# A change to a kernel

A Trainium2 kernel in raw Bass. Each change is traced through the code before it is run; then its result is given, and at the end why.

## The inputs

The reference program's inputs, by name, type and shape:

~~~text
x: float32 [2500, 256]
src: int32 [80000]
dst: int32 [80000]
L0_gnn_W_l: float32 [256, 256]
L0_gnn_W_r: float32 [256, 256]
L0_gnn_b_r: float32 [256]
L0_mix_Wq: float32 [256, 256]
L0_mix_bq: float32 [256]
L0_mix_Wk: float32 [256, 256]
L0_mix_bk: float32 [256]
L0_mix_Wv: float32 [256, 256]
L0_mix_bv: float32 [256]
L0_mix_Wo: float32 [256, 256]
L0_mix_bo: float32 [256]
L0_mix_W1: float32 [256, 1024]
L0_mix_b1: float32 [1024]
L0_mix_W2: float32 [1024, 256]
L0_mix_b2: float32 [256]
L0_mix_ln1_g: float32 [256]
L0_mix_ln1_b: float32 [256]
L0_mix_ln2_g: float32 [256]
L0_mix_ln2_b: float32 [256]
L0_ffn_attention_mask: float32 [8, 1, 1, 512]
L0_ffn_wr: float32 [256, 1]
L0_ffn_br: float32 [1]
L0_ffn_w1: float32 [256, 1024]
L0_ffn_b1: float32 [1024]
L0_ffn_w2: float32 [1024, 256]
L0_ffn_b2: float32 [256]
~~~

## The kernel

This version passes the check below. Parts that the changes do not touch are left out, as marked.

~~~python
import concourse.bass as bass
from concourse import mybir
from contextlib import ExitStack
P = 128
N = 2500
D = 256
DK = D // P
H = 1024
HK = H // P
HEADS = 8
DH = D // HEADS
HPC = P // DH
E = 80000
NT = -(-N // P)
LAST = N - (NT - 1) * P
ET = E // P
W = 4
WPB = P // W
NW = NT * WPB
WG = 5
GW = NW // WG
TPW = 2
RUN = TPW * P
ER = 64
KEYS = W * NT
WPU = 4
UPB = WPB // WPU
TPU = WPU * TPW
TPH = TPU // 2
OH = 4
EP = 125
EK = E // ER // EP
EPS = 1e-5
LO = 2.0 ** 11
KEEP = int(0.5 * N) - 1
NS = -(-KEEP // (2 * P))
SLOTS = 2 * P * NS
ROWS = ["bk", "bv", "bo", "g1", "c1", "b2", "g2", "c2", "bg", "wr", "fb2"]
CW = P + HPC
class Tile:
    def __init__(self, n, j=None):
        self.n, self.j, self.par = n, j, n % 2
        self.i = n if j is None else j * 2 + n
        self.half = n // 2 if j is None else j + n // 2
    def back(self, k):
        return Tile(self.n - k, self.j)
    def real(self):
        return self.j is not None or 0 <= self.n < NT
    def done(self, per=1):
        if self.j is None:
            return per * max(0, min(self.n + 1, NT))
        return self.i * per + per
def steps(eng, total, body):
    for n in range(5):
        body(Tile(n))
    with eng.Fori(0, 7) as j:
        body(Tile(5, j))
        body(Tile(6, j))
    for n in range(19, total):
        body(Tile(n))
def wait(eng, sem, value):
    if not isinstance(value, int) or value > 0:
        eng.wait_ge(sem, value)
def wait_apart(eng, sem, value, met):
    if not isinstance(value, int):
        value = eng.snap(eng.to_reg(value))
    eng.wait_ge(*met)
    eng.wait_ge(sem, value)
class Chain:
    def __init__(self, eng, sem, per, tile=0):
        self.eng, self.sem, self.per, self.base, self.n = eng, sem, per, tile * per, 0
    def __call__(self, ins, met=None):
        self.n += 1
        assert self.n <= self.per
        ins.then_inc(self.sem, 1)
        if met:
            wait_apart(self.eng, self.sem, self.base + self.n, met)
        else:
            self.eng.wait_ge(self.sem, self.base + self.n)
def gps_layer(nc, x, src, dst, w_l, w_r, w_q, w_k, w_v, w_o, w_1, w_2, f_1, f_2, rows, cols, out,
              xq_d, xg_d, w_d, xb_d):
    f32, f16, i32 = mybir.dt.float32, mybir.dt.float16, mybir.dt.int32
    ALU, ACT = mybir.AluOpType, mybir.ActivationFunctionType
    V, G, A, T = nc.vector, nc.gpsimd, nc.scalar, nc.tensor
    NR = len(ROWS)
    ctx = ExitStack()
    with ctx:
        def sb(name, shape, dt=f32):
            return ctx.enter_context(nc.sbuf_tensor(name, shape, dt))
        def over(held, at, shape, dt=f32):
            size, n = {f32: 4, i32: 4, f16: 2}[dt], 1
            for k in shape[1:]:
                n *= k
            end = at + -(-n * size // 4)
            v = held[0:shape[0], at:end].bitcast(dt)[:, 0:n] if dt != f32 else held[0:shape[0], at:end]
            if len(shape) == 3:
                v = v.rearrange("p (a b) -> p a b", a=shape[1])
            if len(shape) == 4:
                v = v.rearrange("p (a b c) -> p a b c", a=shape[1], b=shape[2])
            return v, end
        def sem(name):
            return ctx.enter_context(nc.semaphore(name))
# ... lines 103 to 108 left out
        wo = sb("wo", [P, DK, D])
        wl = sb("wl", [P, DK, D])
        wrr = sb("wrr", [P, DK, D])
        w1 = sb("w1", [P, DK, H])
        w2 = sb("w2", [P, HK, D])
        f1 = sb("f1", [P, DK, H])
        f2 = sb("f2", [P, HK, D])
# ... lines 116 to 120 left out
        later = sb("later", [P, P])
        iota = sb("iota", [P, P, TPH], f16)
# ... lines 123 to 131 left out
        adj_m = sb("adj", [P, NT * P])
        adj = adj_m[:, :].bitcast(f16).rearrange("p (u c d) -> p u c d", u=2, c=NT)
        dlast, at = over(adj_m, 0, [EP, EK, ER], i32)
        e_d, at = over(adj_m, at, [GW, WG, RUN], i32)
        passed, at = over(e_m, 0, [EP, EK, NW], f16)
        e_a, at = over(e_m, 0, [GW, WG, RUN], i32)
        e_b, at = over(e_m, at, [GW, WG, RUN], i32)
        e_c, at = over(e_m, at, [GW, WG, RUN], i32)
# ... lines 140 to 149 left out
        oh_s, at = over(oh_m, 0, [P, OH, 2, P * TPH], f16)
        oh_k, at = over(oh_m, at, [P, OH, 2, KEYS * TPH], f16)
# ... lines 152 to 162 left out
        xs, at = over(hid_m, 0, [P, 2, D])
        lo32, at = over(hid_m, at, [P, D])
        xt_s, at = over(hid_m, at, [P, 2, D])
        qp_s, at = over(hid_m, at, [P, 2, D])
        kb, at = over(oh_m, 0, [P, D])
        kmin, at = over(oh_m, at, [P, D])
        kexp, at = over(oh_m, at, [P, D])
        qb, at = over(oh_m, at, [P, D])
        qmin, at = over(oh_m, at, [P, D])
        qexp, at = over(oh_m, at, [P, D])
        kphi, at = over(oh_m, at, [P, 2, D])
        vv, at = over(oh_m, at, [P, 2, DK, P + 1])
        io_m = sb("io", [P, 6 * D])
        wkv, at = over(io_m, 0, [P, DK, 2 * D])
        wq, at = over(io_m, at, [P, DK, D])
        ksum = sb("ksum", [P, DK])
        kvm = sb("kvm", [P, DK, CW])
        qs, at = over(io_m, 0, [P, 2, D])
        xts, at = over(io_m, at, [P, 2, D])
        xin, at = over(io_m, at, [P, 2, D])
# ... lines 183 to 193 left out
        ht, at = over(hid_m, 0, [P, HK, P])
# ... lines 195 to 205 left out
        wall = sb("wall", [P, NT])
        xn16_m = xn16[:, :, :].rearrange("p c f -> p (c f)").bitcast(f32)
        wrow, at = over(xn16_m, 0, [P, N])
        beats, at = over(xn16_m, at, [P, 2, NT * P], f16)
        scrap, _ = over(e_m, 0, [P, 2, N], f16)
        tok = sb("tok", [P, NT, 2], f16)
        places, at = over(adj_m, 0, [P, SLOTS], f16)
        oh_r, at = over(adj_m, at, [P, 2, SLOTS], f16)
        ahead = sb("ahead", [P, NT])
        n_later = sb("n_later", [P, NT])
        rank = sb("rank", [P, NT])
        stok = sb("stok", [P, 2 * NS, 2])
        sid = sb("sid", [P, 2 * NS], i32)
        gx2, _ = over(acc_m, 0, [P, 2 * NS, 2 * D])
        x2t, at = over(e_m, 0, [P, DK, 2 * P])
        gt, at = over(e_m, at, [P, 2, HK * 2 * P])
        gt = gt.rearrange("p u (m t) -> p u m t", m=HK)
        yo, at = over(hid_m, 0, [P, 2, D])
        ws = sb("ws", [P, 2, 2])
        wt = sb("wt", [NT, P])
        bank = [ctx.enter_context(nc.psum_tensor(f"bank{i}", [P, 512], f32)) for i in range(8)]
        pT, pKV, pQ, pAcc = bank[0:2], bank[2:4], bank[4:6], bank[6:8]
        pW, pG, pX, pN, pH, pY = bank[0:2], bank[2], bank[3], bank[4], bank[5:7], bank[7]
        pS, pK = (bank[0], bank[1], bank[6]), (bank[2], bank[3], bank[7])
        pF, pR = bank[0:2] + bank[5:7], (bank[7], bank[2])
        names = """const rows_in cols_in wkv_in wq_in w_in dst_in pad vset eset epass cnt idx gat
            var rstd ln xs_ready xn_ready x16 x16c xT xTc KV kvb kc kmin kexp kphi Q qb qmin qexp
            qphi acc kvm cov flag etr ecol tot blkc oh win Aev agg num att atc aggr aggn T1 T1c OG
            og ogc ve1 r1 x1c x1p x1 gxb T2 T2c W1 rel W2 y1 ln2c ve2 r2 z1 x2c x2 ve3 r3 ln3c
            xn2 wsum w base wt wtc wd wrow tail beats beaten rank ohr sids sidc wsc ybj ranked picked T3 T3c F1 gel F2 yoc yo
            sx ssrc sdst sg soh smm sc sacc""".split()
        s = {n: sem("s_" + n) for n in names}
        s_x = [sem(f"s_xload{i}") for i in range(4)]
        s_st = [sem(f"s_xtstore{i}") for i in range(2)]
        s_sq = [sem(f"s_qstore{i}") for i in range(2)]
        s_q = [sem(f"s_qload{i}") for i in range(2)]
# ... lines 242 to 247 left out
        CH = NT // 4
        x_t = x[0:(NT - 1) * P, :].rearrange("(c p) f -> p c f", p=P)
        dst_r = dst.rearrange("(t e) -> t e", e=ER)
        src_r = src.rearrange("(t e) -> t e", e=ER)
        src_c = src.rearrange("(n a) -> n a", a=1)
        dst_c = dst.rearrange("(n a) -> n a", a=1)
        NCONST = 27
        VSET = 15
        block = ctx.enter_context(nc.Block())
        @block.sync
        def _(sp):
            sp.dma_start(dlast[:, :, :], dst.rearrange("(p k e) -> p k e", p=EP, e=ER)).then_inc(s["dst_in"], 16)
            for i in range(4):
                n = min(CH * (i + 1), NT - 1)
                sp.dma_start(xn[:, CH * i:n, :], x_t[:, CH * i:n, :]).then_inc(s_x[i], 16)
            sp.wait_ge(s["pad"], 1)
            sp.dma_start(xn[0:LAST, NT - 1, :], x[N - LAST:N, :]).then_inc(s_x[3], 16)
            for w_sb, w_in in ((wo, w_o), (wl, w_l), (wrr, w_r), (w1, w_1), (w2, w_2), (f1, f_1), (f2, f_2)):
                sp.dma_start(w_sb[:, :, :], w_in.rearrange("(k p) n -> p k n", p=P)).then_inc(s["w_in"], 16)
            def store(st):
                t = st.back(1)
                if t.real():
                    sp.wait_ge(s["xTc"], t.done())
                    sp.dma_start(xq_d[t.i, :, 0:D], xt_s[:, t.par, :]).then_inc(s_st[t.par], 16)
                t = st.back(3)
                if t.real():
                    sp.wait_ge(s["qphi"], t.done())
                    sp.dma_start(xq_d[t.i, :, D:2 * D], qp_s[:, t.par, :]).then_inc(s_sq[t.par], 16)
            steps(sp, NT + 3, store)
            for u in range(2):
                sp.wait_ge(s_st[u], 16 * NT // 2)
                sp.wait_ge(s_sq[u], 16 * NT // 2)
            sp.wait_ge(s["flag"], 1)
            fast = sp.value_load(flag[0:1, 0:1], min_val=0, max_val=1)
            with sp.If(fast == 0):
# ... lines 283 to 288 left out
            def load_store(st):
                t = st.back(-1)
                def q_of(t):
                    if t.real():
                        wait(sp, s["num"], t.back(2).done())
                        sp.dma_start(qs[:, t.par, :], xq_d[t.i, :, D:2 * D]).then_inc(s_q[t.par], 16)
                if st.j is None and st.n == 0:
# ... lines 296 to 307 left out
                if t3.real():
                    pair = (xb[:, t3.par, :], xb[:, t3.par, D:2 * D])
                    wait_apart(sp, s["base"], t3.done(), (s["flag"], 1))
                    sp.dma_start(xb_d[bass.ds(t3.i * P, P), :], pair[0]).then_inc(s_bs[t3.par], 16)
                    if t3.j is None and t3.n == NT - 1:
# ... lines 313 to 315 left out
            steps(sp, NT + 3, load_store)
            sp.wait_ge(s["wtc"], 1)
            sp.dma_start(w_d.rearrange("(c p) -> c p", p=P), wt[:, :]).then_inc(s["wd"], 16)
            sp.wait_ge(s["wd"], 16)
            sp.wait_ge(s["agg"], NT)
            sp.dma_start(wrow, w_d[0:N].partition_broadcast(P)).then_inc(s["wrow"], 16)
            sp.wait_ge(s["w_in"], 16 * 7)
            for u in range(2):
                sp.wait_ge(s_bs[u], 16 * NT // 2)
                sp.wait_ge(s_os[u], 16 * NT // 2)
                sp.wait_ge(s_sc[u], 16 * NS)
        @block.gpsimd
        def _(pool):
            link = Chain(pool, s["const"], NCONST)
            G.iota(win0[:, :], pattern=[[W, NW]], base=0, channel_multiplier=0,
                   allow_small_or_imprecise_dtypes=True).then_inc(s["eset"], 1)
            G.iota(key0[:, :], pattern=[[-KEYS * GW, WG]], base=0, channel_multiplier=-KEYS,
                   allow_small_or_imprecise_dtypes=True).then_inc(s["eset"], 1)
            G.memset(one16[:, :], 1.0).then_inc(s["eset"], 1)
            link(G.memset(minus_half[:, :], -0.5))
# ... lines 336 to 359 left out
                        allow_small_or_imprecise_dtypes=True))
            link(G.iota(tok[:, :, 1], pattern=[[1, NT]], base=0, channel_multiplier=0,
                        allow_small_or_imprecise_dtypes=True))
            link(G.iota(n_later[:, :], pattern=[[-P, NT]], base=N - 1, channel_multiplier=-1,
                        allow_small_or_imprecise_dtypes=True))
            link(G.memset(ahead[:, :], 0.0))
            for h in range(HPC):
                r = slice(h * DH, (h + 1) * DH)
                link(G.memset(same_head[r, r], 1.0))
                link(G.memset(head_of[r, h:h + 1], 1.0))
            link(G.memset(acc[:, :, :], 0.0))
            link(G.memset(dacc[:, :], 0.0))
            pool.wait_ge(s["rows_in"], 16)
            link(G.tensor_tensor(cgb[:, :], row["bg"], row["c2"], ALU.add))
            assert link.n == link.per
            with pool.Fori(0, NT) as t:
# ... lines 376 to 381 left out
                c16(G.tensor_tensor(lo32[:, :], xt, hi, ALU.subtract), met=(s["var"], 1))
                G.tensor_tensor(lo, lo32[:, :], scale_lo[:, :].broadcast_to([P, D]), ALU.mult).then_inc(s["x16"], 1)
            pool.wait_ge(s["flag"], 1)
            fast = pool.value_load(flag[0:1, 0:1], min_val=0, max_val=1)
# ... lines 386 to 391 left out
            def norm_tail(st):
                t1, t2, t3 = st.back(1), st.back(2), st.back(3)
                if t3.real():
                    pool.wait_ge(s["ve3"], t3.done())
                    G.tensor_tensor(rs[:, 2:3], ves[:, 2:3], minus_half[:, 0:1], ALU.pow).then_inc(s["r3"], 1)
                    wait_apart(pool, s["xn2"], t3.done(), (s["flag"], 1))
                    G.tensor_tensor(xb[:, t3.par, D:2 * D], x2[:, :], xb[:, t3.par, 0:D], ALU.add).then_inc(s["base"], 1)
                if t1.real():
                    pool.wait_ge(s["ve1"], t1.done())
# ... lines 401 to 404 left out
                    pool.wait_ge(s["x1c"], t1.done())
                    G.tensor_tensor(x1a[:, :], x1a[:, :], row["g1"], ALU.mult).then_inc(s["x1p"], 1)
                    pool.wait_ge(s["x1p"], t1.done())
                    wait(pool, s["T2"], t1.back(2).done())
                    wait(pool, s["ve2"], t1.back(2).done())
                    G.tensor_tensor(x1[:, t1.par, :], x1a[:, :], row["c1"], ALU.add).then_inc(s["x1"], 1)
                if t2.real():
                    pool.wait_ge(s["ve2"], t2.done())
                    G.tensor_tensor(rs[:, 1:2], ves[:, 1:2], minus_half[:, 0:1], ALU.pow).then_inc(s["r2"], 1)
                    pool.wait_ge(s["z1"], t2.done())
                    G.tensor_tensor(z1[:, :], z1[:, :], row["g2"], ALU.mult).then_inc(s["x2c"], 1)
                    pool.wait_ge(s["x2c"], t2.done())
                    wait(pool, s["w"], t2.back(1).done())
                    wait(pool, s["base"], t2.back(1).done())
                    G.tensor_tensor(x2[:, :], z1[:, :], gxb[:, t2.par, :], ALU.add).then_inc(s["x2"], 1)
            pool.wait_ge(s["const"], NCONST)
            steps(pool, NT + 3, norm_tail)
            pool.wait_ge(s["agg"], NT)
            pool.wait_ge(s["num"], NT)
            G.iota(places[:, :], pattern=[[1, SLOTS]], base=0, channel_multiplier=0,
                   allow_small_or_imprecise_dtypes=True).then_inc(s["tail"], 1)
            pool.wait_ge(s["sids"], 1)
            pool.wait_ge(s["aggr"], NT)
            for u in range(2):
                pool.wait_ge(s_bs[u], 16 * NT // 2)
            for c in range(2 * NS):
                G.indirect_dma_start(gx2[:, c, :], None, xb_d[:, :],
                                     bass.IndirectOffsetOnAxis(ap=sid[:, c:c + 1], axis=0)).then_inc(s_gx[c // 2], 16)
            for u in range(2):
                pool.wait_ge(s_os[u], 16 * NT // 2)
            for c in range(2 * NS):
                r = min(P, KEEP - c * P)
                pool.wait_ge(s["yo"], c + 1)
                G.indirect_dma_start(out[:, :], bass.IndirectOffsetOnAxis(ap=sid[0:r, c:c + 1], axis=0),
                                     yo[0:r, c % 2, :], None).then_inc(s_sc[c % 2], 16)
        @block.scalar
        def _(act):
# ... lines 442 to 447 left out
            def qkv(st):
                t = st.back(1)
                if t.real():
                    act.wait_ge(s["xT"], t.done())
                    wait(act, s["Q"], t.back(2).done())
                    if t.j is not None or t.n >= 2:
                        act.wait_ge(s_st[t.par], t.half * 16)
                    A.activation(xt_s[:, t.par, :], pT[t.par][:, 0:D], ACT.Copy).then_inc(s["xTc"], 1)
                t = st.back(2)
                if t.real():
                    act.wait_ge(s["Q"], t.done())
                    wait(act, s["qphi"], t.back(1).done())
                    for m in range(DK):
                        i = A.activation(qb[:, m * P:(m + 1) * P], pQ[t.par][:, m * P:(m + 1) * P], ACT.Identity,
                                         bias=bq[:, m:m + 1])
                    i.then_inc(s["qb"], 1)
                    act.wait_ge(s["kmin"], t.done())
                    wait(act, s["kphi"], t.back(1).done())
                    A.activation(kexp[:, :], kmin[:, :], ACT.Exp).then_inc(s["kexp"], 1)
                    act.wait_ge(s["qmin"], t.done())
                    A.activation(qexp[:, :], qmin[:, :], ACT.Exp).then_inc(s["qexp"], 1)
            steps(act, NT + 2, qkv)
            def adj_out(a, w):
                act.wait_ge(s["win"], a.i * UPB + w + 1)
                if w == 0:
                    wait(act, s["num"], a.back(2).done())
                A.activation(adj[:, a.par, :, w * WPU * W:(w + 1) * WPU * W],
                             pW[w % 2][:, 0:WPU * KEYS].rearrange("p (d c) -> p c d", c=NT), ACT.Copy).then_inc(s["Aev"], 1)
# ... lines 476 to 484 left out
                def relu(half):
                    act.wait_ge(s["W1"], t2.i * 2 + half + 1)
                    for m in range(half * HK // 2, (half + 1) * HK // 2):
                        i = A.activation(ht[:, m, :], pH[half][:, (m % 4) * P:(m % 4 + 1) * P], ACT.Relu,
                                         bias=b1c[:, m:m + 1])
                    i.then_inc(s["rel"], 1)
# ... lines 491 to 499 left out
                if a.real():
                    adj_out(a, 2)
                if a.real():
                    for w in range(3, UPB):
                        adj_out(a, w)
            steps(act, NT + 2, mix)
            for c in range(NT):
                r = min(P, N - c * P)
                act.wait_ge(s["beats"], c + 1)
                wait(act, s["beaten"], c - 1)
                A.activation(scrap[0:r, c % 2, 0:N - c * P],
                             beats[0:r, c % 2, c * P:N], ACT.Copy, accum_out=ahead[0:r, c:c + 1]).then_inc(s["beaten"], 1)
            for q in range(NS):
                act.wait_ge(s["T3"], q + 1)
                A.activation(x2t[:, :, :].rearrange("p k q -> p (k q)"), pX[:, :], ACT.Copy).then_inc(s["T3c"], 1)
                for m in range(HK):
                    if m % 2 == 0:
                        act.wait_ge(s["F1"], q * HK // 2 + m // 2 + 1)
                    if m == 0:
                        wait(act, s["F2"], (q - 1) * 2)
                    i = A.activation(gt[:, q % 2, m, :], pF[m // 2][:, m % 2 * 2 * P:(m % 2 + 1) * 2 * P],
                                     ACT.Gelu_apprx_tanh, bias=fb1c[:, m:m + 1])
                    if m % 2 == 1:
                        i.then_inc(s["gel"], 1)
        @block.vector
        def _(dve):
# ... lines 526 to 533 left out
            for q in range(4):
# ... lines 535 to 544 left out
                if q == 0:
                    dve.wait_ge(s["cnt"], 1)
                    V.tensor_scalar(gidx[:, :], pT[0][0:GW, 0:WG], float((E - RUN) // ER), None,
                                    ALU.min).then_inc(s["idx"], 1)
            dve.wait_ge(s["rstd"], 1)
            e_f = [e[:, :, :].bitcast(f32) for e in (e_a, e_b, e_c, e_d)]
            def sources():
                dve.wait_ge(s["gat"], 16 * 2 * WG)
                link(V.tensor_scalar(e_c[:, :, :], e_a[:, :, :], 7, None, ALU.logical_shift_right))
                link(V.tensor_scalar(e_d[:, :, :], e_a[:, :, :], P - 1, None, ALU.bitwise_and))
            def edge_keys():
                link(V.tensor_copy(e_f[0], e_d[:, :, :]))
                for g in range(WG):
                    i = V.tensor_scalar(e_f[3][:, g, :], e_b[:, g, :], float(NT), key0[:, g:g + 1], ALU.mult, ALU.add)
                link(i)
            def count_found():
                link(V.tensor_tensor(e_f[3], e_f[3], e_c[:, :, :], ALU.add))
                link(V.tensor_scalar(e_f[1], e_f[3], 0.0, None, ALU.is_ge))
                V.scalar_tensor_tensor(out=e_f[2].rearrange("p a b -> p (a b)"),
                                       in0=e_f[3].rearrange("p a b -> p (a b)"), scalar=float(KEYS),
                                       in1=e_f[1].rearrange("p a b -> p (a b)"),
                                       op0=ALU.is_lt, op1=ALU.mult, accum_out=cov[:, :]).then_inc(s["cov"], 1)
            edge_work = {4: sources, NT: edge_keys, NT + 1: count_found}
            def qkv(st):
                if st.real():
                    t = st
                    xt = xn[:, bass.ds(t.i, 1), :].rearrange("p a f -> p (a f)")
                    m = mv[:, bass.ds(t.i, 1), 0:1].rearrange("p a f -> p (a f)")
                    r = rstd[:, bass.ds(t.i, 1)]
                    wait(dve, s["xT"], t.back(2).done())
                    V.tensor_scalar(xs[:, t.par, :], xt, m, r, ALU.subtract, ALU.mult).then_inc(s["xs_ready"], 1)
                    V.tensor_scalar(xt, xt, m, r, ALU.subtract, ALU.mult).then_inc(s["xn_ready"], 1)
                    if t.j is None and t.n == 0:
                        dve.wait_ge(s["rows_in"], 16)
                    if t.j is None and t.n == 2:
                        dve.wait_ge(s["rstd"], 2)
                t = st.back(3)
                if t.real():
                    dve.wait_ge(s["kexp"], t.done())
                    wait(dve, s["acc"], t.back(2).done())
                    V.scalar_tensor_tensor(out=kphi[:, t.par, :], in0=kb[:, :], scalar=0.0, in1=kexp[:, :],
                                           op0=ALU.max, op1=ALU.add).then_inc(s["kphi"], 1)
                    dve.wait_ge(s["qexp"], t.done())
                    if t.j is not None or t.n >= 2:
                        dve.wait_ge(s_sq[t.par], t.half * 16)
                    V.scalar_tensor_tensor(out=qp_s[:, t.par, :], in0=qb[:, :], scalar=0.0, in1=qexp[:, :],
                                           op0=ALU.max, op1=ALU.add).then_inc(s["qphi"], 1)
                t = st.back(2)
                if t.real():
                    dve.wait_ge(s["KV"], t.done())
                    wait(dve, s["kphi"], t.back(1).done())
                    V.tensor_tensor(kb[:, :], pKV[t.par][:, 0:D], row["bk"], ALU.add).then_inc(s["kc"], 1)
                    wait(dve, s["acc"], t.back(2).done())
                    V.tensor_tensor(vv[:, t.par, :, 0:P], pKV[t.par][:, D:2 * D].rearrange("p (k f) -> p k f", k=DK),
                                    row["bv"].rearrange("p (k f) -> p k f", k=DK), ALU.add).then_inc(s["kvb"], 1)
                    dve.wait_ge(s["kc"], t.done())
                    wait(dve, s["kexp"], t.back(1).done())
                    V.tensor_scalar(kmin[:, :], kb[:, :], 0.0, None, ALU.min).then_inc(s["kmin"], 1)
                    dve.wait_ge(s["qb"], t.done())
                    wait(dve, s["qexp"], t.back(1).done())
                    V.tensor_scalar(qmin[:, :], qb[:, :], 0.0, None, ALU.min).then_inc(s["qmin"], 1)
                if st.j is None and st.n in edge_work:
                    edge_work[st.n]()
# ... lines 608 to 691 left out
            def statistics(lk, n, r, out_sem):
                lk(V.bn_stats(bn[:, n, :], r), met=(s["kvm"], 1))
                lk(V.bn_aggr(mvs[:, n, :], bn[:, n, :]))
                V.tensor_scalar(ves[:, n:n + 1], mvs[:, n, 1:2], EPS, None, ALU.add).then_inc(out_sem, 1)
            def after_attention(t):
                lk = Chain(dve, s["ogc"], 4, t.i)
                dve.wait_ge(s["OG"], t.done())
                V.tensor_tensor(r1[:, :], pN[:, 0:D], row["bo"], ALU.add).then_inc(s["ogc"], 1)
                dve.wait_ge(s_xi[t.par], (t.half + 1) * 16)
                wait(dve, s["gxb"], t.back(1).done())
                V.tensor_tensor(gx[:, :], pN[:, D:2 * D], xin[:, t.par, :], ALU.add).then_inc(s["og"], 1)
                lk.n = 1
                dve.wait_ge(s["ogc"], lk.base + 1)
                lk(V.tensor_tensor(r1[:, :], r1[:, :], xn[:, bass.ds(t.i, 1), :].rearrange("p a f -> p (a f)"), ALU.add))
                statistics(lk, 0, r1[:, :], s["ve1"])
            def norm1(t):
                dve.wait_ge(s["r1"], t.done())
                wait(dve, s["x1"], t.back(1).done())
                V.tensor_scalar(x1a[:, :], r1[:, :], mvs[:, 0, 0:1], rs[:, 0:1], ALU.subtract, ALU.mult).then_inc(s["x1c"], 1)
            def after_ff(t):
                lk = Chain(dve, s["ln2c"], 3, t.i)
                dve.wait_ge(s["W2"], t.done())
                V.tensor_tensor(r2[:, :], pY[:, 0:D], row["b2"], ALU.add).then_inc(s["y1"], 1)
                dve.wait_ge(s["y1"], t.done())
                dve.wait_ge(s["x1"], t.done())
                lk(V.tensor_tensor(r2[:, :], r2[:, :], x1[:, t.par, :], ALU.add))
                lk(V.bn_stats(bn[:, 1, :], r2[:, :]), met=(s["kvm"], 1))
                lk(V.bn_aggr(mvs[:, 1, :], bn[:, 1, :]))
                V.tensor_scalar(ves[:, 1:2], mvs[:, 1, 1:2], EPS, None, ALU.add).then_inc(s["ve2"], 1)
            def norm2(t):
                dve.wait_ge(s["r2"], t.done())
                wait(dve, s["x2"], t.back(1).done())
                V.tensor_scalar(z1[:, :], r2[:, :], mvs[:, 1, 0:1], rs[:, 1:2], ALU.subtract, ALU.mult).then_inc(s["z1"], 1)
            def stats3(t):
                lk = Chain(dve, s["ln3c"], 2, t.i)
                dve.wait_ge(s["x2"], t.done())
                statistics(lk, 2, x2[:, :], s["ve3"])
            def norm3(t):
                dve.wait_ge(s["r3"], t.done())
                wait(dve, s["base"], t.back(2).done())
                if t.j is not None or t.n >= 2:
                    dve.wait_ge(s_bs[t.par], t.half * 16)
                    dve.wait_ge(s_os[t.par], t.half * 16)
                V.tensor_scalar(xb[:, t.par, 0:D], x2[:, :], mvs[:, 2, 0:1], rs[:, 2:3], ALU.subtract, ALU.mult).then_inc(s["xn2"], 1)
                dve.wait_ge(s["xn2"], t.done())
                V.tensor_tensor_reduce(out=yb[:, :], in0=xb[:, t.par, 0:D], in1=row["wr"], scale=1.0, scalar=0.0,
                                       op0=ALU.mult, op1=ALU.add, accum_out=wraw[:, :]).then_inc(s["wsum"], 1)
                dve.wait_ge(s["wsum"], t.done())
                V.tensor_tensor(wall[:, bass.ds(t.i, 1)], wraw[:, :], br, ALU.add).then_inc(s["w"], 1)
# ... lines 741 to 771 left out
            steps(dve, NT + 3, mix)
            dve.wait_ge(s["wt"], 1)
            V.tensor_copy(wt[:, :], pX[0:NT, 0:P]).then_inc(s["wtc"], 1)
            dve.wait_ge(s["agg"], NT)
            V.memset(beats[:, :, N:NT * P], 0.0)
            dve.wait_ge(s["wrow"], 16)
            for c in range(NT):
                r = min(P, N - c * P)
                lo, hi = c * P, c * P + r
                wait(dve, s["beaten"], c - 1)
                wait(dve, s["ranked"], c - 1)
                me = wall[0:r, c:c + 1]
                i = V.scalar_tensor_tensor(out=beats[0:r, c % 2, lo:hi], in0=wrow[0:r, lo:hi], scalar=me,
                                           in1=later[0:r, 0:r], op0=ALU.is_le, op1=ALU.mult)
                if hi < N:
                    i = V.tensor_scalar(beats[0:r, c % 2, hi:N], wrow[0:r, hi:N], me, None, ALU.is_le)
                i.then_inc(s["beats"], 1)
            rl = Chain(dve, s["rank"], 2)
            dve.wait_ge(s["beaten"], NT)
            rl(V.tensor_tensor(rank[:, :], n_later[:, :], ahead[:, :], ALU.subtract))
            dve.wait_ge(s["ranked"], NT)
            rl(V.tensor_tensor(rank[:, :], rank[:, :], pN[:, 0:NT], ALU.add))
            dve.wait_ge(s["tail"], 1)
            for c in range(NT):
                r = min(P, N - c * P)
                wait(dve, s["picked"], c - 1)
                V.tensor_scalar(oh_r[0:r, c % 2, :], places[0:r, :], rank[0:r, c:c + 1], None,
                                ALU.is_equal).then_inc(s["ohr"], 1)
            dve.wait_ge(s["picked"], NT)
            V.tensor_copy(stok[:, :, :].rearrange("p c a -> p (c a)"), pY[:, 0:4 * NS]).then_inc(s["sidc"], 1)
            dve.wait_ge(s["sidc"], 1)
            V.scalar_tensor_tensor(out=sid[:, :], in0=stok[:, :, 1], scalar=float(P), in1=stok[:, :, 0],
                                   op0=ALU.mult, op1=ALU.add).then_inc(s["sids"], 1)
            for q in range(NS):
                wk = Chain(dve, s["wsc"], 1, q)
                dve.wait_ge(s_gx[q], 32)
                wait(dve, s["yo"], 2 * q)
                for u in range(2):
                    if u:
                        dve.wait_ge(s["ybj"], 2 * q + 1)
                    i = V.tensor_tensor_reduce(out=yb[:, :], in0=gx2[:, 2 * q + u, 0:D], in1=row["wr"], scale=1.0,
                                               scalar=0.0, op0=ALU.mult, op1=ALU.add, accum_out=ws[:, 0, u:u + 1])
                    i.then_inc(s["ybj"], 1)
                dve.wait_ge(s["ybj"], 2 * q + 2)
                wk(V.tensor_scalar(ws[:, 1, :], ws[:, 0, :], br, None, ALU.add))
                for u in range(2):
                    c = 2 * q + u
                    dve.wait_ge(s["F2"], c + 1)
                    wait(dve, s_sc[u], 16 * q)
                    V.tensor_tensor(yo[:, u, :], pR[u][:, 0:D], row["fb2"], ALU.add).then_inc(s["yoc"], 1)
                    dve.wait_ge(s["yoc"], c + 1)
                    V.scalar_tensor_tensor(out=yo[:, u, :], in0=yo[:, u, :], scalar=ws[:, 1, u:u + 1],
                                           in1=gx2[:, c, D:2 * D], op0=ALU.mult, op1=ALU.add).then_inc(s["yo"], 1)
        @block.tensor
        def _(pe):
# ... lines 827 to 836 left out
            def qkv(st):
                t = st.back(1)
                if t.real():
                    pe.wait_ge(s["xs_ready"], t.done())
                    wait(pe, s["xTc"], t.back(2).done())
                    for k in range(DK):
                        i = T.transpose(pT[t.par][:, k * P:(k + 1) * P], xs[:, t.par, k * P:(k + 1) * P], ident[:, :])
                    i.then_inc(s["xT"], 1)
                t = st.back(2)
                if t.real():
                    pe.wait_ge(s["xTc"], t.done())
                    wait(pe, s["kvb"], t.back(2).done())
                    for k in range(DK):
                        i = T.matmul(pKV[t.par][:, :], xt_s[:, t.par, k * P:(k + 1) * P], wkv[:, k, :],
                                     start=(k == 0), stop=(k == DK - 1))
                    i.then_inc(s["KV"], 1)
                    wait(pe, s["qb"], t.back(2).done())
                    for m in range(DK):
                        for k in range(DK):
                            i = T.matmul(pQ[t.par][:, m * P:(m + 1) * P], wq[:, k, m * P:(m + 1) * P],
                                         xt_s[:, t.par, k * P:(k + 1) * P], start=(k == 0), stop=(k == DK - 1))
                    i.then_inc(s["Q"], 1)
                t = st.back(3)
                if t.real():
                    r = LAST if t.j is None and t.n == NT - 1 else P
                    pe.wait_ge(s["kphi"], t.done())
                    for k in range(DK):
                        i = T.matmul(pAcc[k][:, 0:P + 1], kphi[0:r, t.par, k * P:(k + 1) * P], vv[0:r, t.par, k, :],
                                     start=(t.j is None and t.n == 0), stop=(t.j is None and t.n == NT - 1))
                    i.then_inc(s["acc"], 1)
            steps(pe, NT + 3, qkv)
            pe.wait_ge(s["cov"], 1)
            pe.wait_ge(s["const"], NCONST)
            T.matmul(pQ[0][:, 0:1], ones[0:GW, :], cov[:, :], start=True, stop=True).then_inc(s["tot"], 1)
            pe.wait_ge(s["kvm"], 1)
            for g in range(WG):
# ... lines 873 to 880 left out
            with pe.If(fast == 0):
                with pe.Fori(0, ET) as e:
                    wait_apart(pe, s["sg"], (e + 1) * 16, (s["flag"], 1))
                    with pe.Fori(0, NT) as b:
                        pe.wait_ge(s["soh"], e * NT + b + 1)
                        T.matmul(pG[:, :], oh_e[:, :], msg[:, :], start=True, stop=True)
                        T.matmul(pN[:, 0:1], oh_e[:, :], one16[:, :], start=True, stop=True).then_inc(s["smm"], 1)
            pe.wait_ge(s["w_in"], 16 * 7)
            pe.wait_ge(s["kvm"], 1)
            pe.wait_ge(s["x16"], NT)
            pe.wait_ge(s["vset"], VSET)
            def window(a, w):
                pe.wait_ge(s["oh"], a.i * UPB + w + 1)
                if w >= 2 or a.j is not None or a.n > 0:
                    pe.wait_ge(s["Aev"], a.i * UPB + w - 1)
                for v in range(WPU):
                    for j in range(TPW):
                        h, e = divmod(v * TPW + j, TPH)
                        i = T.matmul(pW[w % 2][:, v * KEYS:(v + 1) * KEYS], oh_s[:, w % OH, h, :, e],
                                     oh_k[:, w % OH, h, :, e], start=(j == 0), stop=(j == TPW - 1))
                i.then_inc(s["win"], 1)
            def to_hidden(w_sb, xt, out_sem):
                for m in range(HK):
                    for k in range(DK):
                        i = T.matmul(pH[m // 4][:, (m % 4) * P:(m % 4 + 1) * P], w_sb[:, k, m * P:(m + 1) * P],
                                     xt[:, k, :], start=(k == 0), stop=(k == DK - 1))
                    if m % 4 == 3:
                        i.then_inc(out_sem, 1)
            def from_hidden(w_sb, h, in_sem, t, out_sem):
                for m in range(HK):
                    pe.wait_ge(in_sem, t.i * 2 + m // 4 + 1)
                    i = T.matmul(pY[:, 0:D], h[:, m, :], w_sb[:, m, :], start=(m == 0), stop=(m == HK - 1))
                i.then_inc(out_sem, 1)
            def mix(st):
# ... lines 915 to 955 left out
                if a.real():
# ... lines 957 to 965 left out
                    for c in range(NT):
                        i = T.matmul(pG[:, :], adj[:, a.par, c, :], xn16[:, c, :], start=(c == 0), stop=(c == NT - 1))
                    i.then_inc(s["agg"], 1)
                    for c in range(NT):
                        i = T.matmul(pN[:, DK * CW:DK * CW + 1], adj[:, a.par, c, :], one16[:, :], start=(c == 0),
                                     stop=(c == NT - 1))
                    i.then_inc(s["num"], 1)
            steps(pe, NT + 2, mix)
            pe.wait_ge(s["w"], NT)
            pe.wait_ge(s["T1c"], NT)
            pe.wait_ge(s["T2c"], NT)
            T.transpose(pX[0:NT, 0:P], wall[:, :], ident[:, :]).then_inc(s["wt"], 1)
            pe.wait_ge(s["og"], NT)
            for c in range(NT):
                r = min(P, N - c * P)
                pe.wait_ge(s["beats"], c + 1)
                for b in range(c, NT):
                    i = T.matmul(pN[:, b:b + 1], beats[0:r, c % 2, b * P:(b + 1) * P], one16[0:r, :],
                                 start=(c == 0 and b == 0), stop=(c == NT - 1))
                i.then_inc(s["ranked"], 1)
            pe.wait_ge(s["y1"], NT)
            for c in range(NT):
                r = min(P, N - c * P)
                pe.wait_ge(s["ohr"], c + 1)
                for b in range(2 * NS):
                    i = T.matmul(pY[:, 2 * b:2 * b + 2], oh_r[0:r, c % 2, b * P:(b + 1) * P], tok[0:r, c, :],
                                 start=(c == 0 and b == 0), stop=(c == NT - 1 and b == 2 * NS - 1))
                i.then_inc(s["picked"], 1)
            pe.wait_ge(s["wtc"], 1)
            pe.wait_ge(s["sidc"], 1)
            pe.wait_ge(s["Aev"], NT * UPB)
            pe.wait_ge(s["rel"], NT * 2)
            pe.wait_ge(s["aggr"], NT)
            def second_layer(q):
                for u in range(2):
                    wait(pe, s["yoc"], 2 * (q - 1) + u + 1)
                    for m in range(HK):
                        if u == 0 and m % 2 == 0:
                            pe.wait_ge(s["gel"], q * HK // 2 + m // 2 + 1)
                        i = T.matmul(pR[u][:, 0:D], gt[:, q % 2, m, u * P:(u + 1) * P], f2[:, m, :],
                                     start=(m == 0), stop=(m == HK - 1))
                    i.then_inc(s["F2"], 1)
            for q in range(NS):
                pe.wait_ge(s_gx[q], 32)
                wait(pe, s["T3c"], q)
                for k in range(DK):
                    for u in range(2):
                        i = T.transpose(pX[:, (k * 2 + u) * P:(k * 2 + u + 1) * P],
                                        gx2[:, 2 * q + u, k * P:(k + 1) * P], ident[:, :])
                i.then_inc(s["T3"], 1)
                if q:
                    second_layer(q - 1)
                pe.wait_ge(s["T3c"], q + 1)
                for m in range(HK):
                    if m % 2 == 0:
                        wait(pe, s["gel"], (q - 1) * HK // 2 + m // 2 + 1)
                    for k in range(DK):
                        i = T.matmul(pF[m // 2][:, m % 2 * 2 * P:(m % 2 + 1) * 2 * P], f1[:, k, m * P:(m + 1) * P],
# ... lines 1024 to 1027 left out
def kernel(**inputs):
# ... lines 1029 to 1045 left out
    for name, v in given:
        v = np.ascontiguousarray(v)
        arrays["in_" + name] = v
        args.append(nc.dram_tensor("in_" + name, v.shape, mybir.dt.from_np(v.dtype), kind="ExternalInput").ap())
    args.append(nc.dram_tensor("out_0", (N, D), mybir.dt.float32, kind="ExternalOutput").ap())
    args.append(nc.dram_tensor("xq_d", (NT, P, 2 * D), mybir.dt.float32, kind="Internal").ap())
    args.append(nc.dram_tensor("xg_d", (NT * P, 2 * D), mybir.dt.float16, kind="Internal").ap())
    args.append(nc.dram_tensor("w_d", (NT * P,), mybir.dt.float32, kind="Internal").ap())
    args.append(nc.dram_tensor("xb_d", (NT * P, 2 * D), mybir.dt.float32, kind="Internal").ap())
# ... lines 1055 to 1058 left out
~~~

## The check

Each version is built for the chip and then run in the instruction-level simulator with its race detector on. The run must end, and the outputs must be finite and agree with the reference within bounds. A version can fail by a data race, a semaphore race, a deadlock, NaN or inf, wrong values, a read of memory that it has not written, or a refusal by the build. The simulator fills memory that was never written with NaN and refuses most reads of bytes that still belong to an earlier tile.

## Change 1, to the kernel above

~~~diff
--- before.py
+++ after.py
@@ -34,7 +34,7 @@
 LO = 2.0 ** 11
 KEEP = int(0.5 * N) - 1
 NS = -(-KEEP // (2 * P))
-SLOTS = 2 * P * NS
+BY_ACT = 12
 ROWS = ["bk", "bv", "bo", "g1", "c1", "b2", "g2", "c2", "bg", "wr", "fb2"]
 CW = P + HPC
 class Tile:
@@ -209,12 +209,20 @@
         beats, at = over(xn16_m, at, [P, 2, NT * P], f16)
         scrap, _ = over(e_m, 0, [P, 2, N], f16)
         tok = sb("tok", [P, NT, 2], f16)
-        places, at = over(adj_m, 0, [P, SLOTS], f16)
-        oh_r, at = over(adj_m, at, [P, 2, SLOTS], f16)
+        oh_r, at = over(adj_m, 0, [P, NT // TPH, P * TPH], f16)
+        oh_r = oh_r.rearrange("p g (n j) -> p g n j", j=TPH)
+        oh_b, at = over(adj_m, at, [P, NT, 2 * NS], f16)
+        tok_b, at = over(adj_m, at, [P, NT, 2 * 2 * NS], f16)
+        tok_b = tok_b.rearrange("p c (a b) -> p c a b", a=2)
+        ranki = sb("ranki", [P, 3, NT], i32)
+        rankh, at = over(adj_m, at, [P, 2, NT], f16)
         ahead = sb("ahead", [P, NT])
+        ahead2 = sb("ahead2", [P, NT])
         n_later = sb("n_later", [P, NT])
         rank = sb("rank", [P, NT])
-        stok = sb("stok", [P, 2 * NS, 2])
+        iota_b = sb("iota_b", [P, 2 * NS], f16)
+        stok = sb("stok", [P, 2, 2 * NS])
+        sidf = sb("sidf", [P, 2 * NS])
         sid = sb("sid", [P, 2 * NS], i32)
         gx2, _ = over(acc_m, 0, [P, 2 * NS, 2 * D])
         x2t, at = over(e_m, 0, [P, DK, 2 * P])
@@ -232,7 +240,7 @@
             var rstd ln xs_ready xn_ready x16 x16c xT xTc KV kvb kc kmin kexp kphi Q qb qmin qexp
             qphi acc kvm cov flag etr ecol tot blkc oh win Aev agg num att atc aggr aggn T1 T1c OG
             og ogc ve1 r1 x1c x1p x1 gxb T2 T2c W1 rel W2 y1 ln2c ve2 r2 z1 x2c x2 ve3 r3 ln3c
-            xn2 wsum w base wt wtc wd wrow tail beats beaten rank ohr sids sidc wsc ybj ranked picked T3 T3c F1 gel F2 yoc yo
+            xn2 wsum w base wt wtc wd wrow beats beaten rank sids sidc wsc ybj ranked picked T3 T3c F1 gel F2 yoc yo f_in rint ohb
             sx ssrc sdst sg soh smm sc sacc""".split()
         s = {n: sem("s_" + n) for n in names}
         s_x = [sem(f"s_xload{i}") for i in range(4)]
@@ -251,7 +259,7 @@
         src_r = src.rearrange("(t e) -> t e", e=ER)
         src_c = src.rearrange("(n a) -> n a", a=1)
         dst_c = dst.rearrange("(n a) -> n a", a=1)
-        NCONST = 27
+        NCONST = 29
         VSET = 15
         block = ctx.enter_context(nc.Block())
         @block.sync
@@ -262,8 +270,8 @@
                 sp.dma_start(xn[:, CH * i:n, :], x_t[:, CH * i:n, :]).then_inc(s_x[i], 16)
             sp.wait_ge(s["pad"], 1)
             sp.dma_start(xn[0:LAST, NT - 1, :], x[N - LAST:N, :]).then_inc(s_x[3], 16)
-            for w_sb, w_in in ((wo, w_o), (wl, w_l), (wrr, w_r), (w1, w_1), (w2, w_2), (f1, f_1), (f2, f_2)):
-                sp.dma_start(w_sb[:, :, :], w_in.rearrange("(k p) n -> p k n", p=P)).then_inc(s["w_in"], 16)
+            weights = {2: (wo, w_o), 3: (wl, w_l), 4: (wrr, w_r), NT - 1: (w1, w_1), NT: (w2, w_2),
+                       NT + 1: (f1, f_1), NT + 2: (f2, f_2)}
             def store(st):
                 t = st.back(1)
                 if t.real():
@@ -273,6 +281,10 @@
                 if t.real():
                     sp.wait_ge(s["qphi"], t.done())
                     sp.dma_start(xq_d[t.i, :, D:2 * D], qp_s[:, t.par, :]).then_inc(s_sq[t.par], 16)
+                if st.j is None and st.n in weights:
+                    w_sb, w_in = weights[st.n]
+                    sp.dma_start(w_sb[:, :, :], w_in.rearrange("(k p) n -> p k n", p=P)).then_inc(
+                        s["w_in" if st.n <= NT else "f_in"], 16)
             steps(sp, NT + 3, store)
             for u in range(2):
                 sp.wait_ge(s_st[u], 16 * NT // 2)
@@ -319,7 +331,6 @@
             sp.wait_ge(s["wd"], 16)
             sp.wait_ge(s["agg"], NT)
             sp.dma_start(wrow, w_d[0:N].partition_broadcast(P)).then_inc(s["wrow"], 16)
-            sp.wait_ge(s["w_in"], 16 * 7)
             for u in range(2):
                 sp.wait_ge(s_bs[u], 16 * NT // 2)
                 sp.wait_ge(s_os[u], 16 * NT // 2)
@@ -363,6 +374,9 @@
             link(G.iota(n_later[:, :], pattern=[[-P, NT]], base=N - 1, channel_multiplier=-1,
                         allow_small_or_imprecise_dtypes=True))
             link(G.memset(ahead[:, :], 0.0))
+            link(G.memset(ahead2[:, :], 0.0))
+            link(G.iota(iota_b[:, :], pattern=[[1, 2 * NS]], base=0, channel_multiplier=0,
+                        allow_small_or_imprecise_dtypes=True))
             for h in range(HPC):
                 r = slice(h * DH, (h + 1) * DH)
                 link(G.memset(same_head[r, r], 1.0))
@@ -419,10 +433,6 @@
                     G.tensor_tensor(x2[:, :], z1[:, :], gxb[:, t2.par, :], ALU.add).then_inc(s["x2"], 1)
             pool.wait_ge(s["const"], NCONST)
             steps(pool, NT + 3, norm_tail)
-            pool.wait_ge(s["agg"], NT)
-            pool.wait_ge(s["num"], NT)
-            G.iota(places[:, :], pattern=[[1, SLOTS]], base=0, channel_multiplier=0,
-                   allow_small_or_imprecise_dtypes=True).then_inc(s["tail"], 1)
             pool.wait_ge(s["sids"], 1)
             pool.wait_ge(s["aggr"], NT)
             for u in range(2):
@@ -503,7 +513,7 @@
                     for w in range(3, UPB):
                         adj_out(a, w)
             steps(act, NT + 2, mix)
-            for c in range(NT):
+            for c in range(BY_ACT):
                 r = min(P, N - c * P)
                 act.wait_ge(s["beats"], c + 1)
                 wait(act, s["beaten"], c - 1)
@@ -564,7 +574,7 @@
                                        in0=e_f[3].rearrange("p a b -> p (a b)"), scalar=float(KEYS),
                                        in1=e_f[1].rearrange("p a b -> p (a b)"),
                                        op0=ALU.is_lt, op1=ALU.mult, accum_out=cov[:, :]).then_inc(s["cov"], 1)
-            edge_work = {4: sources, NT: edge_keys, NT + 1: count_found}
+            edge_work = {0: sources, 1: edge_keys, NT - 1: count_found}
             def qkv(st):
                 if st.real():
                     t = st
@@ -778,30 +788,44 @@
             for c in range(NT):
                 r = min(P, N - c * P)
                 lo, hi = c * P, c * P + r
-                wait(dve, s["beaten"], c - 1)
+                wait(dve, s["beaten"], min(c - 1, BY_ACT))
                 wait(dve, s["ranked"], c - 1)
                 me = wall[0:r, c:c + 1]
+                add = {} if c < BY_ACT else {"accum_out": ahead[0:r, c:c + 1]}
                 i = V.scalar_tensor_tensor(out=beats[0:r, c % 2, lo:hi], in0=wrow[0:r, lo:hi], scalar=me,
-                                           in1=later[0:r, 0:r], op0=ALU.is_le, op1=ALU.mult)
-                if hi < N:
+                                           in1=later[0:r, 0:r], op0=ALU.is_le, op1=ALU.mult, **add)
+                if hi < N and c < BY_ACT:
                     i = V.tensor_scalar(beats[0:r, c % 2, hi:N], wrow[0:r, hi:N], me, None, ALU.is_le)
+                elif hi < N:
+                    i = V.tensor_scalar(beats[0:r, c % 2, hi:N], wrow[0:r, hi:N], me, None, ALU.is_le, ALU.add,
+                                        accum_out=ahead2[0:r, c:c + 1])
                 i.then_inc(s["beats"], 1)
-            rl = Chain(dve, s["rank"], 2)
-            dve.wait_ge(s["beaten"], NT)
+            rl = Chain(dve, s["rank"], 3)
+            dve.wait_ge(s["beaten"], BY_ACT)
+            dve.wait_ge(s["beats"], NT)
+            rl(V.tensor_tensor(ahead[:, :], ahead[:, :], ahead2[:, :], ALU.add))
             rl(V.tensor_tensor(rank[:, :], n_later[:, :], ahead[:, :], ALU.subtract))
             dve.wait_ge(s["ranked"], NT)
             rl(V.tensor_tensor(rank[:, :], rank[:, :], pN[:, 0:NT], ALU.add))
-            dve.wait_ge(s["tail"], 1)
-            for c in range(NT):
-                r = min(P, N - c * P)
-                wait(dve, s["picked"], c - 1)
-                V.tensor_scalar(oh_r[0:r, c % 2, :], places[0:r, :], rank[0:r, c:c + 1], None,
-                                ALU.is_equal).then_inc(s["ohr"], 1)
-            dve.wait_ge(s["picked"], NT)
-            V.tensor_copy(stok[:, :, :].rearrange("p c a -> p (c a)"), pY[:, 0:4 * NS]).then_inc(s["sidc"], 1)
-            dve.wait_ge(s["sidc"], 1)
-            V.scalar_tensor_tensor(out=sid[:, :], in0=stok[:, :, 1], scalar=float(P), in1=stok[:, :, 0],
-                                   op0=ALU.mult, op1=ALU.add).then_inc(s["sids"], 1)
+            dve.wait_ge(s["num"], NT)
+            ri = Chain(dve, s["rint"], 4)
+            ri(V.tensor_scalar(ranki[:, 0, :], rank[:, :], 0.0, None, ALU.max))
+            V.tensor_scalar(ranki[:, 1, :], ranki[:, 0, :], P - 1, None, ALU.bitwise_and)
+            ri(V.tensor_scalar(ranki[:, 2, :], ranki[:, 0, :], 7, None, ALU.logical_shift_right))
+            ri(V.tensor_copy(rankh[:, :, :], ranki[:, 1:3, :]))
+            V.tensor_tensor(oh_r[:, :, :, :], iota[:, :, :].unsqueeze(1).broadcast_to([P, NT // TPH, P, TPH]),
+                            rankh[:, 0, :].rearrange("p (g j) -> p g j", j=TPH).unsqueeze(2).broadcast_to(
+                                [P, NT // TPH, P, TPH]), ALU.is_equal)
+            ri(V.tensor_tensor(oh_b[:, :, :], iota_b[:, :].unsqueeze(1).broadcast_to([P, NT, 2 * NS]),
+                               rankh[:, 1, :].unsqueeze(2).broadcast_to([P, NT, 2 * NS]), ALU.is_equal))
+            V.tensor_tensor(tok_b[:, :, :, :], oh_b[:, :, :].unsqueeze(2).broadcast_to([P, NT, 2, 2 * NS]),
+                            tok[:, :, :].unsqueeze(3).broadcast_to([P, NT, 2, 2 * NS]), ALU.mult).then_inc(s["ohb"], 1)
+            dve.wait_ge(s["picked"], 1)
+            sl = Chain(dve, s["sidc"], 2)
+            sl(V.tensor_copy(stok[:, :, :].rearrange("p a b -> p (a b)"), pY[:, 0:4 * NS]))
+            sl(V.scalar_tensor_tensor(out=sidf[:, :], in0=stok[:, 1, :], scalar=float(P), in1=stok[:, 0, :],
+                                      op0=ALU.mult, op1=ALU.add))
+            V.tensor_scalar(sid[:, :], sidf[:, :], float(N - 1), None, ALU.min).then_inc(s["sids"], 1)
             for q in range(NS):
                 wk = Chain(dve, s["wsc"], 1, q)
                 dve.wait_ge(s_gx[q], 32)
@@ -885,7 +909,7 @@
                         pe.wait_ge(s["soh"], e * NT + b + 1)
                         T.matmul(pG[:, :], oh_e[:, :], msg[:, :], start=True, stop=True)
                         T.matmul(pN[:, 0:1], oh_e[:, :], one16[:, :], start=True, stop=True).then_inc(s["smm"], 1)
-            pe.wait_ge(s["w_in"], 16 * 7)
+            pe.wait_ge(s["w_in"], 16 * 5)
             pe.wait_ge(s["kvm"], 1)
             pe.wait_ge(s["x16"], NT)
             pe.wait_ge(s["vset"], VSET)
@@ -984,18 +1008,18 @@
                                  start=(c == 0 and b == 0), stop=(c == NT - 1))
                 i.then_inc(s["ranked"], 1)
             pe.wait_ge(s["y1"], NT)
+            pe.wait_ge(s["ohb"], 1)
             for c in range(NT):
                 r = min(P, N - c * P)
-                pe.wait_ge(s["ohr"], c + 1)
-                for b in range(2 * NS):
-                    i = T.matmul(pY[:, 2 * b:2 * b + 2], oh_r[0:r, c % 2, b * P:(b + 1) * P], tok[0:r, c, :],
-                                 start=(c == 0 and b == 0), stop=(c == NT - 1 and b == 2 * NS - 1))
-                i.then_inc(s["picked"], 1)
+                i = T.matmul(pY[:, 0:4 * NS], oh_r[0:r, c // TPH, :, c % TPH],
+                             tok_b[0:r, c, :, :].rearrange("p a b -> p (a b)"), start=(c == 0), stop=(c == NT - 1))
+            i.then_inc(s["picked"], 1)
             pe.wait_ge(s["wtc"], 1)
             pe.wait_ge(s["sidc"], 1)
             pe.wait_ge(s["Aev"], NT * UPB)
             pe.wait_ge(s["rel"], NT * 2)
             pe.wait_ge(s["aggr"], NT)
+            pe.wait_ge(s["f_in"], 16 * 2)
             def second_layer(q):
                 for u in range(2):
                     wait(pe, s["yoc"], 2 * (q - 1) + u + 1)
~~~

### Trace

1. Hunks in diff order.
 - `SLOTS` goes and `BY_ACT = 12` comes.
 - Over `adj_m`, `places` and the old `oh_r` give way to a new `oh_r`, `oh_b`, `tok_b` and `rankh`. New tensors are `ranki`, `ahead2`, `iota_b` and `sidf`; `stok` is reshaped.
 - Semaphores `tail` and `ohr` go; `f_in`, `rint` and `ohb` come. `NCONST` goes from 27 to 29.
 - The sync queue issues weights inside `store`, on `w_in` or `f_in`, and its last `w_in` wait goes.
 - Pool gains two `link` instructions and loses the `places` iota with its two waits.
 - ACT counts only tiles 0..11. `edge_work` moves to steps 0, 1 and 19.
 - The DVE tail gets accumulators, an integer split of rank, and one-hots in bulk.
 - PE waits `w_in` 80, `ohb` 1 and `f_in` 32, and does one pick matmul per tile.

2. Constants: NT = 20, LAST = 68, KEEP = 1249, NS = 5, TPH = 4. `adj_m` has 2560 words. `oh_r` is 5*512 f16 = 1280 words, ending at 1280. `oh_b` is 200 f16, to 1380; `tok_b` is 400 f16, to 1580; `rankh` is 40 f16, to 1600. It fits without overlap. Growth in SBUF is about 380 bytes; no total can be formed. Semaphores rise by one, to fewer than 150.

3. Are the weight loads all issued and counted? `steps(sp, NT + 3, store)` unrolls n = 0..4 and 19..22; keys 2, 3, 4, 19, 20, 21 and 22 all fall there with `j` None. n <= 20 gives five loads on `w_in`, 80; n = 21 and 22 give 32 on `f_in`. PE waits exactly 80 before `mix` and 32 before f1 is read, so only the full sum is waited for. That respects the Trainium skill's DMA rule that an intermediate semaphore value says nothing about which bytes landed. f2 is read later on the same queue. Another waiter in omitted lines cannot be seen.

4. Can `sources` at step 0 hang? It waits `gat` 160. The gathers need `gidx`, which DVE wrote with `idx` before `qkv`. In the old code `sources` ran at the end of step 4, so the gathers could not need all of Pool's `Fori(0, NT)` loop, which needs `xn_ready` from all 20 tiles. The issuing Pool lines are omitted, and whether they need a DVE result from steps 0..4 is not printed; the printed operand need is only `idx`.

5. Does early edge work clobber anything? `passed` is 3200 words of `e_m` and overlaps e_a, e_b and e_c. DVE passes `cnt` 1 before `idx`, so the PE reading of `passed` precedes the gathers and the e_c write. e_d occupies words 640..1919 of `adj_m`, clear of `dlast`. The qkv temporaries lie over `oh_m` and `hid_m`. Chain order stays sources, keys, count. `key0` comes from `eset`, an early Pool result; its exact DVE wait is omitted, but the window pass behind `cnt` comes after that stage. `cov` is still waited for by PE.

6. Pool constants: two extra links match 27 + 2, and `assert link.n == link.per` holds. `ahead2` and `iota_b` are written before const 29; Pool's `norm_tail` waits for 29 and DVE needs `x1`, `x2` from it, so the DVE tail is ordered behind.

7. Beats loop. At c = 0 and 1 the waits are void. At c = 2 it waits beaten 1 and ranked 1, freeing half 0. At c = 12, beaten 11 covers tile 10. At c = 13, min(12, 12) covers tile 11. At c = 14..19, beaten 12 is already met and ranked c-1 guards PE. ACT emits 12 beaten increments. No deadlock.

8. Are the counts right? For c >= 12 the diagonal piece goes to `ahead[0:r, c]`, the rest to `ahead2[0:r, c]`. At c = 19, hi = 2500 = N, no second instruction runs, and `ahead2` keeps its zero. Columns below 12 of `ahead2` are zero. `tensor_scalar` has no second scalar, and `ALU.add` acts as the reduction over 0/1 values into `accum_out`; this is the builder meaning that remains least certain. The accumulators are f32 though the streams are f16. DVE waits beats 20 and beaten 12 before adding `ahead` and `ahead2`, which satisfies the Trainium skill's warning that a Vector read after a Vector write needs a semaphore.

9. Rank split. Chain `rint`: max (1), and, shift (2), copy (3), oh_r and oh_b (4); four as declared. The `and` carries no increment, but the later shift on the same queue does, and the copy follows. Rank is an integer, so conversion to int32 is exact. Padding rows of tile 19 have `n_later` negative, zero `ahead` and zero columns of `beats`; max makes 0, and PE reads only 0:68.

10. Shapes. `oh_r` takes [P,5,128,4]; in0 is iota with a repeated group dimension, in1 is rankh [5,1,4] repeated over 128. Three free dimensions fit the three-dimension operands the Trainium skill gives for `s3s3d3_tt`. `tok_b` is [20,2,10] from oh_b repeated over a and tok repeated over b. Partition remains dim 0. The value `iota[p, n, j] = n` is not printed, but its shape and role with `oh_s[..., :, e]` require it.

11. Who else still uses `adj_m`? The removed `tail` stood for agg 20 and num 20. DVE now waits `agg` NT before beats and `num` NT before any of these writes; PE's last adj read increments `num`, and ACT's adj writes precede it. `ranki` is separate memory. Closed by `dve.wait_ge(s["num"], NT)`.

12. Pick. After `ohb` 1, which comes behind the oh_r write and the waited oh_b write, PE runs c = 0 with start, 1..18 accumulating, 19 with stop, all on the same 20 columns of pY. One bank, one group; `first_mm` clears once, as the skill's PSUM page wants. `y1` NT frees pY. Column a*10 + b at partition n sums tok[a] of the token with rank b*128 + n. Ranks at or above 1280 match nothing. f16 holds 0..127 exactly.

13. `picked` rises once and is waited at 1. stok [P,2,10] matches the column order; sidf = stok[1]*128 + stok[0], then min with 2499 into int32. `sidc` counts 2; PE's wait for 1 is met by the copy out of pY. Pool waits `sids`. The removed Pool waits lose nothing: `sids` implies `num` and `agg`, and `aggr` stays. ACT writes x2t after its own scrap: it waits `T3`, which comes behind `beaten` 12 through `ohb`.

14. Weighing: no printed fault appears. The riskiest access is the bulk one-hot over `adj_m`, closed by the `num` wait; remaining doubts are the accumulator form of `tensor_scalar` and unseen gather placement. The forecast is a pass.

Verdict before the run: it passes the check (chance of passing: 82 in 100).

### Result

The version passed the check.

## Why change 1 passed

A near version produced NaN or inf:

~~~text
NonfiniteError: adj has 600 nonfinite elements, 2.34375%
~~~

From that version to this one:

~~~diff
--- before.py
+++ after.py
@@ -215,5 +215,5 @@
         tok_b, at = over(adj_m, at, [P, NT, 2 * 2 * NS], f16)
         tok_b = tok_b.rearrange("p c (a b) -> p c a b", a=2)
-        ranki, at = over(adj_m, at, [P, 3, NT], i32)
+        ranki = sb("ranki", [P, 3, NT], i32)
         rankh, at = over(adj_m, at, [P, 2, NT], f16)
         ahead = sb("ahead", [P, NT])
@@ -810,5 +810,5 @@
             dve.wait_ge(s["num"], NT)
             ri = Chain(dve, s["rint"], 4)
-            ri(V.tensor_copy(ranki[:, 0, :], rank[:, :]))
+            ri(V.tensor_scalar(ranki[:, 0, :], rank[:, :], 0.0, None, ALU.max))
             V.tensor_scalar(ranki[:, 1, :], ranki[:, 0, :], P - 1, None, ALU.bitwise_and)
             ri(V.tensor_scalar(ranki[:, 2, :], ranki[:, 0, :], 7, None, ALU.logical_shift_right))
~~~

The padding rows could most easily have broken it. For tile 19, `n_later` is 2499 − 128·19 − p = 67 − p, so partitions 68 to 127 get −1 to −60. `ahead` and `ahead2` are zero there from their memsets, since the accumulators write only rows `0:r`, and the rank column of `pN` is zero because `beats[:, :, N:NT * P]` is zeroed. The line that keeps it right is `ri(V.tensor_scalar(ranki[:, 0, :], rank[:, :], 0.0, None, ALU.max))`.

The near version copied the rank unclamped. (The other differing line only moves `ranki` out of `adj_m` and changes no value.) A logical right shift by 7 of an int32 from −1 to −60 gives 2^25 − 1, since the sign bits are shifted down as data. `ri(V.tensor_copy(rankh[:, :, :], ranki[:, 1:3, :]))` then converts it to f16, whose largest finite value is 65504, so `rankh[:, 1, 19]` becomes inf on 60 partitions.

The `oh_b` instruction reads that through `broadcast_to([P, NT, 2 * NS])`: 128·20·10 = 25600 elements, of which 60·1·10 = 600 are inf, which is 2.34375%. The message names `adj`, the tensor under `rankh`. It names no instruction, so `oh_b` is likely, but both counts fit. The rule is in the code, the f16 range and the message: a negative value must not reach a narrow float through a logical shift that leaves it past that float's largest finite value, if anything then reads it.

With `max` the padding gives 0, and PE reads only `oh_r[0:r, ...]` and `tok_b[0:r, ...]`, with r = 68.

The trace in hindsight. The forecast was right. Step 9 holds the deciding fact: "Padding rows of tile 19 have `n_later` negative" and "max makes 0". It did not follow what the shift and f16 copy make of an unclamped −1, so the clamp's purpose was only half reached, and step 14 named the bulk one-hot over `adj_m`, closed by the `num` wait, as the riskiest place instead.

One clause of step 8 is false: of the streams in the DVE beats loop only `beats` is f16, while `wrow` and `later` are f32; its conclusion stands. Recounted, the 1600 words in `adj_m`, the 380 added bytes, the `w_in` sum 80, the `f_in` sum 32 and the beaten values hold.

Steps 4 and 5 rested partly on left-out Pool and DVE lines; step 10 guessed `iota[p, n, j] = n`; step 2's semaphore total includes unprinted ones. The pass settles in the simulator the accumulator form of `tensor_scalar` and the early `sources`. Neither is shown on a chip (not run).

To carry over. When a change splits a computed rank into digits by integer mask and logical shift for a narrow float, work out the rank in the padding rows: where the one-hot instructions read those rows, a negative one must be clamped before the shift or its shifted digit otherwise kept within the float's finite range, even if later matmuls skip those rows.
